# A change to a kernel

A Trainium2 kernel in raw Bass. Each change is traced through the code before it is run; then its result is given, and at the end why.

## The inputs

From the reference program:

~~~python
kernel_name = 'mk_decoder_postln_d1_seqx_r4_c9a954'
~~~

The reference program's inputs, by name, type and shape:

~~~text
x: float32 [32, 128, 512]
ctx_2048: float32 [32, 128, 512]
L0_attn_in_proj_w: float32 [2192, 512]
L0_attn_conv_w: float32 [1152, 4]
L0_attn_conv_b: float32 [1152]
L0_attn_dt_bias: float32 [16]
L0_attn_A_log: float32 [16]
L0_attn_D: float32 [16]
L0_attn_norm_w: float32 [1024]
L0_attn_out_proj_w: float32 [512, 1024]
L0_xattn_Wq: float32 [512, 512]
L0_xattn_bq: float32 [512]
L0_xattn_Wk: float32 [512, 512]
L0_xattn_bk: float32 [512]
L0_xattn_Wv: float32 [512, 512]
L0_xattn_bv: float32 [512]
L0_xattn_Wo: float32 [512, 512]
L0_xattn_bo: float32 [512]
L0_ffn_w_gate: float32 [2048, 512]
L0_ffn_w_up: float32 [2048, 512]
L0_ffn_w_down: float32 [512, 2048]
~~~

## The kernel

This version passes the check below. Parts that the changes do not touch are left out, as marked.

~~~python
from contextlib import ExitStack
import concourse.bass as bass
from concourse import mybir
ALU = mybir.AluOpType
ACT = mybir.ActivationFunctionType
F32 = mybir.dt.float32
F32R = mybir.dt.float32r
BF16 = mybir.dt.bfloat16
AX_X = mybir.AxisListType.X
P = 128
SEQ = 128
GROUP = 4
D = 512
KD = D // P
COLS = GROUP * SEQ
# ... lines 16 to 18 left out
TAPS = 4
HA, DA = 16, 32
FF = 2048
KF = FF // P
MAGIC = 12582912.0
LN_EPS, RMS_EPS, Q_EPS = 1e-5, 1e-6, 1e-5
class Chain:
    def __init__(self, eng, sem, per_group):
        self.eng, self.sem, self.per_group, self.g, self.n = eng, sem, per_group, 0, 0
# ... lines 28 to 50 left out
def mamba_phase(nc, x, x_t, w_in_t, conv_w, conv_b, dt_bias, a_log, d_skip, norm_w, w_out_t, x1):
# ... lines 52 to 64 left out
    FOR_NEXT = ("x", "dtp", "bc", "dt", "bct")
    ctx = ExitStack()
    with ctx:
        def sb(name, shape, dt=F32):
            return ctx.enter_context(nc.sbuf_tensor(name, shape, dt))
        def ps(name, shape):
            return ctx.enter_context(nc.psum_tensor(name, shape, F32))
        def sem(name):
            return ctx.enter_context(nc.semaphore(name))
# ... lines 74 to 83 left out
        ones, scrap, minus_half = (columns[:, i:i + 1] for i in range(3))
# ... lines 85 to 101 left out
        work = [ps(f"work{b}", [P, COLS]) for b in range(4)]
# ... lines 103 to 121 left out
        z_done, bc_taps_done, h_taps_done, gate_done, g_m_done, hdt_done, ss_done, resid_done = (
# ... lines 123 to 262 left out
        def _(act):
# ... lines 264 to 292 left out
            def bc(g, _):
# ... lines 294 to 296 left out
                for i in range(2):
                    act.activation(bc_t[:, i], bank_of[("bc", 0)][i * NS:(i + 1) * NS, :], ACT.Identity, bias=cb_bc[:, i:i + 1],
                                   scale=cw_bc[:, i, TAPS - 1:TAPS]).then_inc(bc_tap, 1)
# ... lines 300 to 307 left out
            def h(g, m):
# ... lines 309 to 314 left out
                act.activation(h_t[:, m], bank_of[("h", m)][:], ACT.Identity, bias=cb_h[:, m:m + 1],
                               scale=cw_h[:, m, TAPS - 1:TAPS]).then_inc(h_tap, 1)
# ... lines 317 to 342 left out
        def _(pe):
# ... lines 344 to 361 left out
            def project(g, kind, n, lo, m=P):
                bank = fill(g, is_last(g) and kind not in FOR_NEXT, kind, n)
# ... lines 364 to 374 left out
            def turn_dt(g, _):
                pe.wait_ge(read["dtp"], g + 1)
                bank = fill(g, False, "dt", 0)
# ... lines 378 to 391 left out
            def segments(g, n):
# ... lines 393 to 403 left out
                bank = fill(g, is_last(g), "cb", j)
                pe.matmul(bank[:, 0:SEQ], bc_t[:, 0, t], bc_t[:, 1, t], start=True, stop=True).then_inc(filled["cb"], 1)
            def turn(g, j):
                if j == 0:
                    pe.wait_ge(h_ready, g * ME + ME)
                for half in range(2):
                    bank = fill(g, is_last(g), "turn", 2 * j + half)
# ... lines 411 to 425 left out
            def square_sum(g, j):
                pe.wait_ge(sq_done, g * GROUP + j + 1)
                bank = fill(g, is_last(g), "ss", j)
# ... lines 429 to 431 left out
            def output(g, j):
# ... lines 433 to 436 left out
                bank = fill(g, is_last(g), "out", j)
# ... lines 438 to 444 left out
        def _(dve):
# ... lines 446 to 448 left out
            def time_steps(g, _):
# ... lines 450 to 466 left out
                own_dt.then_wait(dve.tensor_tensor(a[:], dt[:], bc16(neg_a[:]), ALU.mult))
                own_dt.then_wait(dve.tensor_scalar(a_hi[:].bitcast(F32R), a[:], 1.0, None, ALU.mult))
# ... lines 469 to 479 left out
            def silu(out, t, ready):
                dve.scalar_tensor_tensor(out, t, 1.0, out, ALU.add, ALU.mult).then_inc(ready, 1)
# ... lines 482 to 500 left out
            def gate(g, m):
                dve.wait_ge(gate_tanh, g * ME + m + 1)
                dve.scalar_tensor_tensor(gate_t[:, m], gate_t[:, m], 1.0, bank_of[("gate", m)][:], ALU.add,
                                         ALU.mult).then_inc(gate_done, 1)
            def c_dot_b(g, n):
# ... lines 506 to 510 left out
                dve.tensor_tensor(g_m[:], bank_of[("cb", j)][:, 0:SEQ], upto[:], ALU.mult).then_inc(g_m_done, 1)
            def turn(g, j):
                dve.wait_ge(y_filled1[j % 2], g * 2 + j // 2)
                for half in range(2):
                    wait_filled(dve, g, "turn", 2 * j + half)
                    hh = slice(half * HS // 2, (half + 1) * HS // 2)
                    dve.tensor_tensor(hdt[:, j % 2, hh, :], bank_of[("turn", 2 * j + half)][:].rearrange("p (h c) -> p h c", c=PS),
                                      dt[:, j, hh].unsqueeze(2).to_broadcast([P, HS // 2, PS]), ALU.mult).then_inc(hdt_done, 1)
            def decays(g, j):
                dve.wait_ge(g_m_done, g * GROUP + j + 1)
                for q in range(NQ):
                    dve.wait_ge(exp_done, (g * GROUP + j) * NQ + q + 1)
                    dve.tensor_tensor(decay[:, j % 2, q], decay[:, j % 2, q],
                                      g_m[:].unsqueeze(1).to_broadcast([P, QH, SEQ]), ALU.mult).then_inc(mt_done, 1)
# ... lines 525 to 537 left out
            def mean_square(g, j):
                wait_filled(dve, g, "ss", j)
                dve.wait_ge(resid_done, g * GROUP + j)
                dve.tensor_scalar(rms[:, 0:1], bank_of[("ss", j)][:, 0:1], 0.25 / E, RMS_EPS, ALU.mult, ALU.add).then_inc(ss_done, 1)
            def residual(g, j):
# ... lines 543 to 545 left out
                dve.scalar_tensor_tensor(xr[:, j % 2], bank_of[("out", j)][:], rms[:, 1:2], xr[:, j % 2, :], ALU.mult,
                                         ALU.add).then_inc(resid_done, 1)
                dve.wait_ge(resid_done, g * GROUP + j + 1)
                norm_stats(dve, own, scrap[:], xr[:, j % 2], stats[:], mean_var[:, j % 2]).then_inc(var_done, 1)
            def norm(g, j):
                dve.wait_ge(rstd_done, g * GROUP + j + 1)
                dve.tensor_scalar(xr[:, j % 2], xr[:, j % 2], mean_var[:, j % 2, 0:1], rstd[:, j % 2],
                                  ALU.subtract, ALU.mult).then_inc(x1_done, 1)
# ... lines 554 to 557 left out
            for t in (cw_h, cb_h, cw_bc, cb_bc, norm_col):
                dve.tensor_scalar(t[:], t[:], 0.5, None, ALU.mult).then_inc(halved, 1)
            dve.tensor_scalar(neg_a[:], neg_a[:], -1.0, None, ALU.mult).then_inc(halved, 1)
# ... lines 561 to 563 left out
            for m in range(ME):
                dve.tensor_scalar(w_out[:, m, :], w_out[:, m, :], norm_col[:, m:m + 1], None, ALU.mult).then_inc(w_out_scaled, 1)
# ... lines 566 to 568 left out
def attention_phase(nc, x1, ctx_t, wq_t, bq, wk_t, bk, wv_t, bv, wo_t, bo, x2, ffn):
    n_groups = x1.shape[0] // COLS
    TB = 2
    NB = SEQ // TB
    BQ = NB // 4
    RB = 16 * HA
    OUTSIDE = -1e30
    ctx = ExitStack()
    with ctx:
        def sb(name, shape, dt=F32):
            return ctx.enter_context(nc.sbuf_tensor(name, shape, dt))
        def ps(name, shape):
            return ctx.enter_context(nc.psum_tensor(name, shape, F32))
        def sem(name):
            return ctx.enter_context(nc.semaphore(name))
        w = {k: [sb(f"w_{k}_{part}", [P, KD, D], F32R) for part in ("hi", "lo")] for k in "kvq"}
        x1g, x1_t = sb("x1g", [P, GROUP, D]), [sb(f"x1_t_{part}", [P, KD, COLS], F32R) for part in ("hi", "lo")]
        proj = [sb(f"proj{b}", [P, KD, COLS]) for b in range(2)]
        heads = {"k": sb("heads_k", [P, HA, SEQ])}
        w["o"] = [sb(f"w_o_{part}", [P, KD, D], F32R) for part in ("hi", "lo")]
        bias = {k: sb(f"b_{k}", [P, KD]) for k in "kvq"}
        bo_bc = sb("bo_bc", [P, D])
# ... lines 591 to 595 left out
        xres = sb("xres", [P, GROUP, D])
        heads["v"] = sb("heads_v", [P, HA, SEQ])
        heads["q"] = sb("heads_q", [P, TB, HA, NB])
# ... lines 599 to 601 left out
        top, total, inv = sb("top", [P, NB]), sb("total", [P, NB]), sb("inv", [P, NB])
        attn = sb("attn", [P, HA, SEQ])
        r2 = sb("r2", [P, 2, D])
        stats, mean_var, rstd = sb("stats_b", [P, 6]), sb("mean_var_b", [P, 2, 2]), sb("rstd_b", [P, 2, 1])
        work = [ps(f"workb{b}", [P, COLS]) for b in range(4)]
# ... lines 607 to 613 left out
        consts, mask_ready = sem("consts_b"), sem("mask_ready")
# ... lines 615 to 617 left out
        regrouped = {k: sem(f"{k}_regrouped") for k in "kvq"}
        scores_done, masked, shifted, exped, inv_done, normed, turned, v_turned, pv_done, pv_read = (
            sem(n) for n in ("scores_done", "masked", "shifted", "exped", "inv_done", "normed", "turned", "v_turned",
                             "pv_done", "pv_read"))
        xres_ready, resid_done, var_done, rstd_done, x2_done, dve_own = (
# ... lines 623 to 626 left out
        shares = [(t, 4) for t in (*filled.values(), *evac.values(), masked, shifted, exped, inv_done, normed, turned,
                                   pv_read, resid_done, var_done, rstd_done, x2_done, ctx_hi, ctx_lo, x1_lo, attn_hi, attn_lo)]
        shares += [(t, RB) for t in regrouped.values()]
        shares += [(t, 1) for t in (scores_done, v_turned, pv_done, xres_ready)] + [(dve_own, DVE_STEPS)]
# ... lines 631 to 633 left out
        def split_weight(act, low, k):
            if act is not None:
                act.wait_ge(loaded_wb[k], 16)
            for c in range(KD):
                split(act, low, w[k][0][:, c], w[k][1][:, c], w_raw[k][:, c * D:(c + 1) * D], w_hi_b, w_lo_b,
                      "kvqo".index(k) * KD + c + 1)
        block = ctx.enter_context(nc.Block())
        def groups(eng, step):
            step(1, True, False)
            with eng.Fori(2, n_groups + 1) as g:
# ... lines 644 to 646 left out
        def _(sp):
            for semaphore, share in shares:
                sp.sem_inc(semaphore, share)
            for k, view in (("k", wk_t), ("v", wv_t), ("q", wq_t), ("o", wo_t)):
                sp.dma_start(w_raw[k].rearrange("p (k n) -> p k n", k=KD),
                             view.rearrange("(k p) n -> p k n", p=P)).then_inc(loaded_wb[k], 16)
            with nc.allow_non_contiguous_dma(reason="small per-channel constants"):
                for k, view in (("k", bk), ("v", bv), ("q", bq)):
# ... lines 655 to 664 stand in the diff
                        for j in range(GROUP):
                            to, of = slice(j * DA, (j + 1) * DA), slice(i * DA, (i + 1) * DA)
                            if k == "q":
                                dst, part = heads[k][to].rearrange("d a h b -> d (a h) b")[:, i::4, :], q_parts[of, j]
                            else:
                                dst, part = heads[k][to, i::4, :], src[of, :, j * SEQ:(j + 1) * SEQ]
                            sp.dma_start(dst, part).then_inc(regrouped[k], 16)
                if now:
                    sp.wait_ge(scores_done, g)
                    regroup("k", proj[0])
                    sp.wait_ge(v_turned, g)
                    regroup("v", proj[1])
                if before:
                    sp.wait_ge(pv_read, (g - 1) * 4 + 4)
                    if now:
                        sp.wait_ge(ctx_lo, g * 4 + 4)
                    for j in range(GROUP):
                        for i in range(GROUP):
                            sp.dma_start(raw_t[i * DA:(i + 1) * DA, :, j * SEQ:(j + 1) * SEQ],
                                         attn[j * DA:(j + 1) * DA, i::4, :]).then_inc(attn_arrived[j], 16)
                if now:
                    regroup("q", proj[0])
                if before:
                    for j in range(GROUP):
                        sp.wait_ge(x2_done, (g - 1) * GROUP + j + 1)
                        sp.dma_start(x2.rearrange("(n p) d -> p n d", p=P)[:, bass.ds((g - 2) * GROUP + j, 1), :],
                                     r2[:, j % 2:j % 2 + 1, :]).then_inc(x2_stored[j % 2], 16)
            groups(sp, step)
            for b in range(2):
# ... lines 694 to 699 stand in the diff
            pool.affine_select(out=identb[:], in_=identb[:], compare_op=ALU.not_equal, fill=1.0, base=0,
                               pattern=[[-1, P]], channel_multiplier=1).then_inc(consts, 1)
# ... lines 702 to 704 left out
            def step(g, now, before, more=True):
                if now:
                    pool.wait_ge(filled["t"], g * 4)
                    pool.dma_start(x1g[:], x1.rearrange("(n p) d -> p n d", p=P)[:, bass.ds((g - 1) * GROUP, GROUP), :]).then_inc(loaded_x1, 16)
                if before:
                    p = g - 1
                    pool.wait_ge(resid_done, p * 4)
                    pool.dma_start(xres[:], x1.rearrange("(n p) d -> p n d", p=P)[:, bass.ds((p - 1) * GROUP, GROUP), :]).then_inc(loaded_xres, 16)
                    for r in range(4):
                        b = slice(r * BQ, (r + 1) * BQ)
                        pool.wait_ge(inv_done, p * 4 + r + 1)
                        pool.tensor_tensor(prob[:, b], prob[:, b], inv[:, b].unsqueeze(2).to_broadcast([P, BQ, HA * TB]),
                                           ALU.mult).then_inc(normed, 1)
                    pool.wait_ge(loaded_b, 16 * 4)
                    pool.wait_ge(loaded_xres, p * 16)
                    pool.tensor_tensor(xres[:], xres[:], bo_bc[:].unsqueeze(1).to_broadcast([P, GROUP, D]),
                                       ALU.add).then_inc(xres_ready, 1)
# ... lines 722 to 724 left out
                if now and more:
# ... lines 726 to 734 left out
            pool.wait_ge(consts, 3)
# ... lines 736 to 742 left out
        def _(act):
            split_weight(act, None, "k")
            def step(g, now, before):
                def project(k, m, dst):
                    act.wait_ge(filled[k], g * 4 + m + 1)
                    dst, src = dst[:, m], work[m][:]
                    if k == "q":
                        dst, src = q_out[:, :, :, m, :], src.rearrange("p (j a b) -> p j a b", j=GROUP, a=TB)
                    act.activation(dst, src, ACT.Identity, bias=bias[k][:, m:m + 1]).then_inc(evac[k], 1)
# ... lines 752 to 755 left out
                if now:
# ... lines 757 to 763 left out
                            split_weight(act, None, k)
                        act.wait_ge(loaded_b, 16 * 4)
# ... lines 766 to 779 stand in the diff
                    act.wait_ge(regrouped["v"], g * RB)
                    for m in range(KD):
                        project("v", m, proj[1])
                    act.wait_ge(filled["q"], g * 4)
                    for k in range(KD):
                        act.wait_ge(filled["t"], g * 4 + k + 1)
                        act.activation(x1_t[0][:, k], work[k][:], ACT.Copy).then_inc(evac["t"], 1)
# ... lines 787 to 793 left out
                if now:
                    act.wait_ge(regrouped["k"], g * RB + RB)
                for m in range(KD):
                    if before and m >= 2:
                        attention(2 * m - 4)
                    if now:
# ... lines 800 to 807 stand in the diff
            pe.wait_ge(consts, 3)
            q_blocks = heads["q"][:].rearrange("p a h b -> p (a h) b")
            k_blocks = heads["k"][:].rearrange("p h (a b) -> p a h b", a=TB)
# ... lines 811 to 816 left out
            def step(g, now, before):
                def project(k, src, last, value):
                    for m in range(KD):
                        if last is not None:
                            pe.wait_ge(last, value + m + 1)
                        for c in range(KD):
                            mm = matmul3(pe, work[m][:], [t[:, c, m * P:(m + 1) * P] for t in w[k]],
                                         [t[:, c, :] for t in src], c == 0, c == KD - 1)
                        mm.then_inc(filled[k], 1)
                if now:
                    pe.wait_ge(ctx_lo, g * 4 + 4)
                    if before:
                        pe.wait_ge(resid_done, (g - 2) * 4 + 4)
# ... lines 830 to 836 left out
                    for k in range(KD):
                        pe.wait_ge(evac["v"], g * 4 + k + 1)
# ... lines 839 to 844 stand in the diff
                    pe.wait_ge(turned, (g - 1) * 4 + 4)
                    pe.sem_inc(pairs_begun, 1)
# ... lines 847 to 852 stand in the diff
                        pe.wait_ge(w_lo_b, 4 * KD)
                    project("q", x1_t, x1_lo, g * 4)
                if before:
# ... lines 856 to 861 stand in the diff
                                         [t[:, c, :] for t in w["o"]], c == 0, c == KD - 1)
                        mm.then_inc(filled["o"], 1)
                if now:
                    pe.wait_ge(pv_read, g * 4)
                    pe.wait_ge(regrouped["k"], g * RB + RB)
                    pe.wait_ge(regrouped["q"], g * RB + RB)
# ... lines 868 to 870 left out
                    mm.then_inc(scores_done, 1)
            groups(pe, step)
        @block.vector
        def _(dve):
            dve.wait_ge(consts, 3)
            dve.tensor_reduce(own_half[:], identb[:].rearrange("p (j a h) -> p a j h", a=TB, h=HA), mybir.AxisListType.XY, ALU.add).then_inc(mask_ready, 1)
            dve.wait_ge(mask_ready, 1)
            dve.tensor_scalar(pair_mask[:], own_half[:].unsqueeze(2).to_broadcast([P, TB, HA]), 1.0, -OUTSIDE, ALU.subtract,
                              ALU.mult).then_inc(mask_ready, 1)
# ... lines 880 to 882 left out
            def step(g, now, before):
                p = g - 1
                if now:
# ... lines 886 to 890 left out
                if before:
                    chain = Chain(dve, dve_own, DVE_STEPS)
                    chain.group(p)
                    dve.wait_ge(scores_done, p + 1)
                    dve.wait_ge(turned, p * 4)
                    for r in range(4):
                        b = slice(r * BQ, (r + 1) * BQ)
                        dve.tensor_tensor(prob[:, b], pair[r][:], mask_bc, ALU.add).then_inc(masked, 1)
                        dve.wait_ge(masked, p * 4 + r + 1)
                        chain.then_wait(dve.tensor_reduce(top[:, b], prob[:, b], AX_X, ALU.max))
                        dve.tensor_tensor(prob[:, b], prob[:, b], top[:, b].unsqueeze(2).to_broadcast([P, BQ, HA * TB]),
                                          ALU.subtract).then_inc(shifted, 1)
                    for r in range(4):
# ... lines 904 to 906 left out
                        chain.then_wait(dve.tensor_reduce(total[:, b], prob[:, b], AX_X, ALU.add))
                        dve.reciprocal(inv[:, b], total[:, b]).then_inc(inv_done, 1)
                    dve.wait_ge(pv_done, p)
                    for r in range(4):
# ... lines 911 to 916 stand in the diff
                        split(None, dve, x1_t[0][:, k], x1_t[1][:, k], work[k][:], evac["t"], x1_lo, g * 4 + k + 1)
                    dve.wait_ge(regrouped["v"], g * RB + RB)
                    dve.wait_ge(pv_done, p + 1)
                    dve.transpose(v_rows[:], heads["v"][:].rearrange("p h (a b) -> p b a h", a=TB)).then_inc(v_turned, 1)
                if before:
                    def norm(j):
                        dve.wait_ge(rstd_done, p * GROUP + j + 1)
                        dve.tensor_scalar(r2[:, j % 2, :], r2[:, j % 2], mean_var[:, j % 2, 0:1], rstd[:, j % 2],
                                          ALU.subtract, ALU.mult).then_inc(x2_done, 1)
                    dve.wait_ge(xres_ready, p + 1)
                    for j in range(GROUP):
# ... lines 928 to 930 left out
                        dve.tensor_tensor(r2[:, j % 2], work[j][:], xres[:, j], ALU.add).then_inc(resid_done, 1)
                        dve.wait_ge(resid_done, p * 4 + j + 1)
# ... lines 933 to 938 stand in the diff
class FfnWeights:
    PIECE = 2048
# ... lines 941 to 960 stand in the diff
    LEVELS = 127.0
    ctx = ExitStack()
    with ctx:
        def sb(name, shape, dt=F32):
            return ctx.enter_context(nc.sbuf_tensor(name, shape, dt))
        def ps(name, shape):
            return ctx.enter_context(nc.psum_tensor(name, shape, F32))
        def sem(name):
            return ctx.enter_context(nc.semaphore(name))
        sb("raw_space", [P, 3, 4, ffn.PIECE])
        tern = [sb(f"tern_{k}", [P, 4, ffn.PIECE], BF16) for k in "gud"]
        w_gate = tern[0][:].rearrange("p a b -> p (a b)").rearrange("p (k n) -> p k n", k=KD)
        w_up = tern[1][:].rearrange("p a b -> p (a b)").rearrange("p (k n) -> p k n", k=KD)
        w_down = tern[2][:].rearrange("p a b -> p (a b)").rearrange("p (k n) -> p k n", k=KF)
        raw_gu = [r[:].rearrange("p a b -> p (a b)").rearrange("p (k n) -> p k n", k=KD) for r in ffn.raw[0:2]]
# ... lines 976 to 983 stand in the diff
        sh = sb("sh", [P, 2, 5])
        xv = sb("xv", [P, D])
        xq_t = sb("xq_t", [P, KD, SEQ], BF16)
        gate = sb("gate", [P, 2, 512])
        u, v = sb("u", [P, NF, 512]), sb("v", [P, KF, P])
        hq_t = sb("hq_t", [P, KF, SEQ], BF16)
        r3 = sb("r3", [P, 2, D])
        stats, mean_var, rstd = sb("stats_c", [P, 6]), sb("mean_var_c", [P, 2, 2]), sb("rstd_c", [P, 2, 1])
        out_tile = sb("out_tile", [P, 2, D])
        minus_magic = sb("minus_magic", [P, 1])
        gate_ps = [ps(f"gate_ps{b}", [P, 512]) for b in range(2)]
# ... lines 995 to 1003 stand in the diff
        v_done, turn_filled, hq_done, down_filled = (sem(n) for n in ("v_done", "turn_filled", "hq_done", "down_filled"))
        resid_done, var_done, rstd_done, out_done = (
# ... lines 1006 to 1010 left out
        shares = [(t, T) for t in (xv_done, xturn_filled, xq_done, sx_done, v_done, down_filled, resid_done, var_done,
                                   rstd_done, out_done)]
# ... lines 1013 to 1023 stand in the diff
                step(GROUP + j, 1, j, j == 0, False)
            with eng.Fori(2, n_groups) as g:
# ... lines 1026 to 1031 left out
        def _(sp):
            for semaphore, share in shares:
                sp.sem_inc(semaphore, share)
            with sp.Fori(1, n_groups + 1) as g:
                for j in range(GROUP):
                    sp.wait_ge(resid_done, (g - 1) * GROUP + j + 1)
                    sp.dma_start(x2s[:, j:j + 1, :], x2.rearrange("(n p) d -> p n d", p=P)[:, bass.ds((g - 1) * GROUP + j, 1), :]).then_inc(loaded_x2[j], 16)
# ... lines 1039 to 1056 stand in the diff
                    pool.wait_ge(var_done, n + 1)
                    pool.tensor_tensor(rstd[:, j % 2], mean_var[:, j % 2, 1:2], minus_half_c[:], ALU.pow).then_inc(rstd_done, 1)
                    pool.wait_ge(out_done, n + 1)
                    pool.dma_start(out.rearrange("(n p) d -> p n d", p=P)[:, bass.ds((g - 1) * GROUP + j, 1), :],
                                   out_tile[:, j % 2:j % 2 + 1, :]).then_inc(out_stored[j % 2], 16)
            for b in range(2):
# ... lines 1063 to 1077 stand in the diff
                act.wait_ge(xturn_filled, n + 1)
                act.activation(xq_t[:].rearrange("p k t -> p (k t)"), xturn_ps[:], ACT.Identity, bias=minus_magic[:]).then_inc(xq_done, 1)
            def quantised_h(n, quarters):
                act.wait_ge(down_filled, n)
                for q in quarters:
                    act.wait_ge(turn_filled, n * NF + q + 1)
                    act.activation(hq_t[:, q * 4:q * 4 + 4, :].rearrange("p k t -> p (k t)"), turn_ps[q % 2][:], ACT.Identity,
                                   bias=minus_magic[:]).then_inc(hq_done, 1)
            def step(n, g, j, first, last):
# ... lines 1087 to 1093 stand in the diff
                if not first:
                    quantised_h(n - 1, range(2))
                if not last:
                    quantised_x(n + 1)
# ... lines 1098 to 1112 stand in the diff
                for k in range(KD):
                    mm = pe.transpose(xturn_ps[:, k * P:(k + 1) * P], xv[:, k * P:(k + 1) * P], identc[:])
                mm.then_inc(xturn_filled, 1)
            def turn_v(n, q):
                pe.wait_ge(v_done, n + 1)
                pe.wait_ge(hq_done, n * NF + q - 1)
# ... lines 1119 to 1121 left out
            def down(n, q):
                if q == 0:
                    pe.wait_ge(resid_done, n)
                pe.wait_ge(hq_done, n * NF + q + 1)
                for i in range(4):
                    k = 4 * q + i
                    mm = pe.matmul(down_ps[:], hq_t[:, k, :], w_down[:, k, :], start=(k == 0), stop=(k == KF - 1))
                if q == NF - 1:
                    mm.then_inc(down_filled, 1)
            def finish(n, between):
# ... lines 1132 to 1134 left out
                for q in range(2, NF):
                    turn_v(n, q)
                    down(n, q - 2)
                for q in range(NF - 2, NF):
                    down(n, q)
            def step(n, g, j, first, last):
                pe.wait_ge(xq_done, n + 1)
# ... lines 1142 to 1148 stand in the diff
                    mm.then_inc(gate_filled, 1)
                    pe.wait_ge(u_done, n * NF + f - 1)
# ... lines 1151 to 1153 left out
                def next_x():
                    if not last:
# ... lines 1156 to 1180 stand in the diff
                s = sx[:, j % 2]
                dve.wait_ge(loaded_x2[j], g * 16 + 16)
                own.then_wait(dve.tensor_reduce(s[:, 0:1], x2s[:, j], AX_X, ALU.max, apply_absolute_value=True))
                own.then_wait(dve.tensor_scalar(s[:, 1:2], s[:, 0:1], Q_EPS, 1.0 / LEVELS, ALU.max, ALU.mult))
                own.then_wait(dve.reciprocal(s[:, 2:3], s[:, 1:2]))
                dve.wait_ge(xturn_filled, n)
                dve.tensor_scalar(xv[:], x2s[:, j], s[:, 2:3], MAGIC, ALU.mult, ALU.add).then_inc(xv_done, 1)
                dve.wait_ge(sig_done, (n - 1) * NF)
                dve.tensor_scalar(s[:, 3:5], w_scale[:, 0:2], s[:, 1:2], None, ALU.mult).then_inc(sx_done, 1)
                own.end()
            def quantise_h(n, j):
# ... lines 1192 to 1194 left out
                own.then_wait(dve.tensor_reduce(s[:, 0:1], u[:].rearrange("p f c -> p (f c)"), AX_X, ALU.max,
                                                apply_absolute_value=True))
                own.then_wait(dve.tensor_scalar(s[:, 0:1], s[:, 0:1], t[:, 4:5], Q_EPS, ALU.mult, ALU.max))
                own.then_wait(dve.tensor_scalar(s[:, 1:2], s[:, 0:1], 1.0 / LEVELS, None, ALU.mult))
                own.then_wait(dve.reciprocal(s[:, 2:3], s[:, 1:2]))
                own.then_wait(dve.tensor_scalar(s[:, 3:4], s[:, 2:3], t[:, 4:5], None, ALU.mult))
                dve.wait_ge(turn_filled, n * NF)
                dve.tensor_scalar(v[:].rearrange("p a b -> p (a b)"), u[:].rearrange("p f c -> p (f c)"), s[:, 3:4], MAGIC,
                                  ALU.mult, ALU.add).then_inc(v_done, 1)
                own.then_wait(dve.tensor_scalar(s[:, 4:5], s[:, 1:2], w_scale[:, 2:3], None, ALU.mult))
                own.end()
            def residual(n, j):
# ... lines 1207 to 1210 left out
                dve.scalar_tensor_tensor(r3[:, j % 2], down_ps[:], sh[:, j % 2, 4:5], x2s[:, j], ALU.mult, ALU.add).then_inc(resid_done, 1)
                dve.wait_ge(resid_done, n + 1)
                norm_stats(dve, own, scrap[:], r3[:, j % 2], stats[:], mean_var[:, j % 2]).then_inc(var_done, 1)
                own.end()
            def norm(n, g, j):
# ... lines 1216 to 1219 left out
                dve.tensor_scalar(out_tile[:, j % 2, :], r3[:, j % 2], mean_var[:, j % 2, 0:1], rstd[:, j % 2],
                                  ALU.subtract, ALU.mult).then_inc(out_done, 1)
            def step(n, g, j, first, last):
# ... lines 1223 to 1229 stand in the diff
                    dve.tensor_tensor(u[:, f], gate[:, f % 2], up_ps[f % 2][:], ALU.mult).then_inc(u_done, 1)
                    if f == 0 and not last:
                        quantise_x(n + 1, g if j < GROUP - 1 else g + 1, (j + 1) % GROUP)
                    if f == 1 and begun:
                        residual(n - 2, (j + 2) % GROUP)
                    if f == 2 and begun:
# ... lines 1236 to 1247 stand in the diff
        "ctx_2048_t", "L0_xattn_Wq_t", "L0_xattn_bq", "L0_xattn_Wk_t", "L0_xattn_bk", "L0_xattn_Wv_t", "L0_xattn_bv",
        "L0_xattn_Wo_t", "L0_xattn_bo", "L0_ffn_w_gate_t", "L0_ffn_w_up_t", "L0_ffn_w_down_t"]
def decoder_layer(nc, *args):
    mamba_ins, attn_ins, ffn_ins, out = args[0:10], args[10:19], args[19:22], args[22]
    tokens = mamba_ins[0].shape[0]
    x1 = nc.dram_tensor("x1", [tokens, D], F32, kind="Internal").ap()
    x2 = nc.dram_tensor("x2", [tokens, D], F32, kind="Internal").ap()
    mamba_phase(nc, *mamba_ins, x1)
    with ExitStack() as stack:
        ffn = FfnWeights(nc, stack, *ffn_ins)
        attention_phase(nc, x1, *attn_ins, x2, ffn)
        ffn_phase(nc, x2, ffn, out)
def kernel(**inputs):
# ... lines 1261 to 1266 left out
    for n in ("x", "ctx_2048"):
        full[n] = full[n].reshape(-1, D)
# ... lines 1269 to 1281 left out
~~~

## The check

Each version is built for the chip and then run in the instruction-level simulator with its race detector on. The run must end, and the outputs must be finite and agree with the reference within bounds. A version can fail by a data race, a semaphore race, a deadlock, NaN or inf, wrong values, a read of memory that it has not written, or a refusal by the build. The simulator fills memory that was never written with NaN and refuses most reads of bytes that still belong to an earlier tile.

## Change 1, to the kernel above

~~~diff
--- before.py
+++ after.py
@@ -655,10 +655,6 @@
                     sp.dma_start(bias[k][:], view.rearrange("(m p) -> p m", p=P)).then_inc(loaded_b, 16)
                 sp.dma_start(bo_bc[:], bo.partition_broadcast(P)).then_inc(loaded_b, 16)
             def step(g, now, before):
-                if not now:
-                    sp.wait_ge(scores_done, g)
-                    sp.wait_ge(v_turned, g)
-                    ffn.load(sp)
                 def regroup(k, src):
                     sp.wait_ge(evac[k], g * 4 + 4)
                     for i in range(GROUP):
@@ -694,6 +690,7 @@
                 sp.wait_ge(x2_stored[b], (n_groups + 1) * 32)
         @block.gpsimd
         def _(pool):
+            pool.memset(ffn.ones[:], 1.0).then_inc(ffn.ones_set, 1)
             pool.memset(minus_half_b[:], -0.5).then_inc(consts, 1)
             pool.memset(identb[:], 0.0).then_inc(consts, 1)
             pool.wait_ge(consts, 2)
@@ -766,14 +763,23 @@
                     act.wait_ge(regrouped["q"], g * RB)
                     for m in range(2):
                         project("k", m, proj[0])
+                magnitudes = heads["v"][:].rearrange("p h s -> p (h s)")
+                if not now:
+                    act.wait_ge(regrouped["q"], g * RB)
+                    ffn.load(act, 0)
+                    ffn.load(act, 1)
+                    act.wait_ge(scores_done, g)
+                    act.wait_ge(v_turned, g)
+                    ffn.load(act, 2)
+                    ffn.sum_magnitudes(act, 0, magnitudes)
                 if before:
                     for r in range(4):
                         b = slice(r * BQ, (r + 1) * BQ)
                         act.wait_ge(shifted, (g - 1) * 4 + r + 1)
                         act.activation(prob[:, b], prob[:, b], ACT.Exp).then_inc(exped, 1)
                 if not now:
-                    for i in range(2):
-                        ffn.sum_magnitudes(act, i, heads["q"][:].rearrange("p a h b -> p (a h b)"))
+                    for i in (1, 2):
+                        ffn.sum_magnitudes(act, i, magnitudes)
                 if now:
                     for m in range(2, KD):
                         project("k", m, proj[0])
@@ -800,8 +806,6 @@
                         project("q", m, proj[0])
                     if before and m >= 2:
                         attention(2 * m - 3)
-                if not now:
-                    ffn.sum_magnitudes(act, 2, heads["q"][:].rearrange("p a h b -> p (a h b)"))
             groups(act, step)
         @block.tensor
         def _(pe):
@@ -839,6 +843,8 @@
                         for j in range(GROUP):
                             mm = pe.transpose(work[k][:, j * SEQ:(j + 1) * SEQ], x1g[:, j, k * P:(k + 1) * P], identb[:])
                         mm.then_inc(filled["t"], 1)
+                if not now:
+                    ffn.total(pe, 0, work[0][:, 0:4])
                 if before:
                     pe.wait_ge(masked, (g - 1) * 4 + 4)
                     pe.wait_ge(v_turned, (g - 1) + 1)
@@ -847,6 +853,9 @@
                     for rows, r, i, b in blocks():
                         mm = pe.matmul(pair[r][rows, i, :], v_rows[rows, b, :], prob_t[rows, b, :], start=True, stop=True)
                     mm.then_inc(pv_done, 1)
+                if not now:
+                    for i in (1, 2):
+                        ffn.total(pe, i, work[i][:, 0:4])
                 if now:
                     pe.wait_ge(x1_lo, g * 4 + 4)
                     if not before:
@@ -856,6 +865,8 @@
                     for j in range(GROUP):
                         if now:
                             pe.wait_ge(evac["q"], g * 4 + j + 1)
+                        else:
+                            pe.wait_ge(ffn.scales, 9)
                         pe.wait_ge(attn_lo, (g - 1) * 4 + j + 1)
                         for c in range(KD):
                             mm = matmul3(pe, work[j][:], [t[:, c, j * SEQ:(j + 1) * SEQ] for t in in_t],
@@ -911,6 +922,14 @@
                         b = slice(r * BQ, (r + 1) * BQ)
                         dve.wait_ge(normed, p * 4 + r + 1)
                         dve.transpose(prob_t[:, b], prob[:, b]).then_inc(turned, 1)
+                if not now:
+                    ffn.scale(dve, 0, work[0][:, 0:4])
+                    for a in range(4):
+                        ffn.round(dve, 0, a)
+                    for i in (1, 2):
+                        ffn.scale(dve, i, work[i][:, 0:4])
+                    for a in range(4):
+                        ffn.round(dve, 1, a)
                 if now:
                     dve.wait_ge(filled["q"], g * 4)
                     for k in range(KD):
@@ -933,6 +952,8 @@
                         norm_stats(dve, chain, scrap[:], r2[:, j % 2], stats[:], mean_var[:, j % 2]).then_inc(var_done, 1)
                         if j >= 1:
                             norm(j - 1)
+                        if not now:
+                            ffn.round(dve, 2, j)
                     norm(GROUP - 1)
                     chain.end()
             groups(dve, step)
@@ -941,20 +962,40 @@
     def __init__(self, nc, stack, wg_t, wu_t, wd_t):
         self.views = (wg_t, wu_t, wd_t)
         self.abs_sum = stack.enter_context(nc.sbuf_tensor("abs_sum", [P, 3, 4], F32))
+        self.ones, self.scale_of, self.inv_of = (stack.enter_context(nc.sbuf_tensor(n, [P, w], F32)) for n, w in
+                                                 (("ones_sq", P), ("w_scale", 3), ("w_inv", 3)))
         self.loaded = [stack.enter_context(nc.semaphore(f"loaded_{k}")) for k in "gud"]
-        self.summed = stack.enter_context(nc.semaphore("summed"))
+        self.ones_set, self.summed, self.totals, self.scales, self.clipped, self.rounded = (
+            stack.enter_context(nc.semaphore(n)) for n in ("ones_set", "summed", "totals", "scales", "clipped", "rounded"))
         with ExitStack() as first:
             self.raw = [first.enter_context(nc.sbuf_tensor(f"raw_{k}", [P, 4, self.PIECE], F32)) for k in "gud"]
-    def load(self, sp):
-        for raw, view, loaded, n in zip(self.raw, self.views, self.loaded, (KD, KD, KF)):
-            sp.dma_start(raw[:].rearrange("p a b -> p (a b)").rearrange("p (k n) -> p k n", k=n),
-                         view.rearrange("(k p) n -> p k n", p=P)).then_inc(loaded, 16)
+    def load(self, eng, i):
+        eng.dma_start(self.raw[i][:].rearrange("p a b -> p (a b)").rearrange("p (k n) -> p k n", k=(KD, KD, KF)[i]),
+                      self.views[i].rearrange("(k p) n -> p k n", p=P)).then_inc(self.loaded[i], 16)
     def sum_magnitudes(self, act, i, magnitudes):
         act.wait_ge(self.loaded[i], 16)
         for a in range(4):
             if i + a:
                 act.wait_ge(self.summed, 4 * i + a)
             act.activation(magnitudes, self.raw[i][:, a], ACT.Abs, accum_out=self.abs_sum[:, i, a:a + 1]).then_inc(self.summed, 1)
+    def total(self, pe, i, bank):
+        pe.wait_ge(self.ones_set, 1)
+        pe.wait_ge(self.summed, 4 * i + 4)
+        pe.matmul(bank, self.ones[:], self.abs_sum[:, i], start=True, stop=True).then_inc(self.totals, 1)
+    def scale(self, dve, i, bank):
+        s = self.scale_of[:, i:i + 1]
+        dve.wait_ge(self.totals, i + 1)
+        dve.tensor_reduce(s, bank, AX_X, ALU.add).then_inc(self.scales, 1)
+        dve.wait_ge(self.scales, 3 * i + 1)
+        dve.tensor_scalar(s, s, 1.0 / (D * FF), Q_EPS, ALU.mult, ALU.add).then_inc(self.scales, 1)
+        dve.wait_ge(self.scales, 3 * i + 2)
+        dve.reciprocal(self.inv_of[:, i:i + 1], s).then_inc(self.scales, 1)
+        dve.wait_ge(self.scales, 3 * i + 3)
+    def round(self, dve, i, a):
+        piece = self.raw[i][:, a]
+        dve.tensor_scalar(piece, piece, self.inv_of[:, i:i + 1], 1.0, ALU.mult, ALU.min).then_inc(self.clipped, 1)
+        dve.wait_ge(self.clipped, 4 * i + a + 1)
+        dve.tensor_scalar(piece, piece, -1.0, MAGIC, ALU.max, ALU.add).then_inc(self.rounded, 1)
 def ffn_phase(nc, x2, ffn, out):
     n_groups = x2.shape[0] // COLS
     NF = FF // 512
@@ -976,8 +1017,7 @@
         gu_pieces = [[(r[:, :, f * 512:(f + 1) * 512], t[:, :, f * 512:(f + 1) * 512]) for r, t in zip(raw_gu, (w_gate, w_up))]
                      for f in range(NF)]
         down_pieces = [(ffn.raw[2][:, a], tern[2][:, a]) for a in range(4)]
-        ones_sq = sb("ones_sq", [P, P])
-        w_scale, w_inv = sb("w_scale", [P, 3]), sb("w_inv", [P, 3])
+        w_scale = ffn.scale_of
         identc, minus_half_c, scrap = sb("identc", [P, P]), sb("minus_half_c", [P, 1]), sb("scrap_c", [P, 1])
         x2s = sb("x2s", [P, GROUP, D])
         sx = sb("sx", [P, 2, 5])
@@ -995,9 +1035,8 @@
         up_ps = [ps(f"up_ps{b}", [P, 512]) for b in range(2)]
         turn_ps = [ps(f"turn_ps{b}", [P, 512]) for b in range(2)]
         xturn_ps, down_ps = ps("xturn_ps", [P, 512]), ps("down_ps", [P, D])
-        consts, totals, scales = sem("consts_c"), sem("totals"), sem("scales")
-        clipped, shifted, ternary = sem("clipped"), sem("shifted_w"), sem("ternary")
-        down_clipped, down_shifted = sem("down_clipped"), sem("down_shifted")
+        consts = sem("consts_c")
+        ternary_a, ternary_b = sem("ternary_a"), sem("ternary_b")
         loaded_x2 = [sem(f"loaded_x2_{j}") for j in range(GROUP)]
         xv_done, xturn_filled, xq_done, sx_done = (sem(n) for n in ("xv_done", "xturn_filled", "xq_done", "sx_done"))
         gate_filled, up_filled, sig_done, u_done = (sem(n) for n in ("gate_filled", "up_filled", "sig_done", "u_done"))
@@ -1013,11 +1052,6 @@
         shares += [(t, T * NF) for t in (gate_filled, up_filled, sig_done, u_done, turn_filled, hq_done)]
         shares += [(x_own, T * DVE_X), (u_own, T * DVE_U), (r_own, T * DVE_R)]
         shares += [(t, 16) for t in loaded_x2]
-        def clip(eng, piece, i, done):
-            eng.tensor_scalar(piece, piece, w_inv[:, i:i + 1], 1.0, ALU.mult, ALU.min).then_inc(done, 1)
-        def shift(eng, piece, clip_done, n, done):
-            eng.wait_ge(clip_done, n)
-            eng.tensor_scalar(piece, piece, -1.0, MAGIC, ALU.max, ALU.add).then_inc(done, 1)
         block = ctx.enter_context(nc.Block())
         def tiles(eng, step, end):
             for j in range(GROUP):
@@ -1039,18 +1073,12 @@
         @block.gpsimd
         def _(pool):
             pool.memset(minus_half_c[:], -0.5).then_inc(consts, 1)
-            pool.memset(ones_sq[:], 1.0).then_inc(consts, 1)
             pool.memset(minus_magic[:], -MAGIC).then_inc(consts, 1)
             pool.memset(identc[:], 0.0).then_inc(consts, 1)
-            pool.wait_ge(consts, 4)
+            pool.wait_ge(consts, 3)
             pool.affine_select(out=identc[:], in_=identc[:], compare_op=ALU.not_equal, fill=1.0, base=0,
                                pattern=[[-1, P]], channel_multiplier=1).then_inc(consts, 1)
-            pool.wait_ge(consts, 5)
-            pool.wait_ge(scales, 3)
-            for a in range(4):
-                clip(pool, down_pieces[a][0], 2, down_clipped)
-            for a in range(4):
-                shift(pool, down_pieces[a][0], down_clipped, a + 1, down_shifted)
+            pool.wait_ge(consts, 4)
             with pool.Fori(1, n_groups + 1) as g:
                 for j in range(GROUP):
                     n = g * GROUP + j
@@ -1063,15 +1091,10 @@
                 pool.wait_ge(out_stored[b], n_groups * 32)
         @block.scalar
         def _(act):
-            act.wait_ge(consts, 5)
-            def ternary_gu(f):
-                for i, (r, t) in enumerate(gu_pieces[f]):
-                    act.wait_ge(shifted, 2 * f + i + 1)
-                    act.activation(t, r, ACT.Identity, bias=minus_magic[:]).then_inc(ternary, 1)
-            def ternary_down():
-                for a, (r, t) in enumerate(down_pieces):
-                    act.wait_ge(down_shifted, a + 1)
-                    act.activation(t, r, ACT.Identity, bias=minus_magic[:]).then_inc(ternary, 1)
+            act.wait_ge(consts, 4)
+            act.wait_ge(ffn.rounded, 12)
+            def ternary(piece):
+                act.activation(piece[1], piece[0], ACT.Identity, bias=minus_magic[:]).then_inc(ternary_a, 1)
             def quantised_x(n):
                 act.wait_ge(gate_filled, n * NF)
                 act.wait_ge(up_filled, n * NF)
@@ -1087,7 +1110,7 @@
                 act.wait_ge(sx_done, n + 1)
                 for f in range(NF):
                     if first and f + 1 < NF:
-                        ternary_gu(f + 1)
+                        ternary(gu_pieces[f + 1][0])
                     act.wait_ge(gate_filled, n * NF + f + 1)
                     act.wait_ge(u_done, n * NF + f - 1)
                     act.activation(gate[:, f % 2], gate_ps[f % 2][:], ACT.Sigmoid, scale=sx[:, j % 2, 3:4]).then_inc(sig_done, 1)
@@ -1098,15 +1121,14 @@
                 if not first:
                     quantised_h(n - 1, range(2, NF))
                 else:
-                    ternary_down()
+                    for piece in down_pieces[0::2]:
+                        ternary(piece)
+            ternary(gu_pieces[0][0])
             quantised_x(GROUP)
-            ternary_gu(0)
             tiles(act, step, lambda n: quantised_h(n - 1, range(NF)))
         @block.tensor
         def _(pe):
-            pe.wait_ge(consts, 5)
-            pe.wait_ge(ffn.summed, 12)
-            pe.matmul(down_ps[:, 0:12], ones_sq[:], ffn.abs_sum[:].rearrange("p i a -> p (i a)"), start=True, stop=True).then_inc(totals, 1)
+            pe.wait_ge(consts, 4)
             def turn_x(n):
                 pe.wait_ge(xv_done, n + 1)
                 pe.wait_ge(xq_done, n)
@@ -1142,7 +1164,8 @@
                 for f in range(NF):
                     cols = slice(f * 512, (f + 1) * 512)
                     if first:
-                        pe.wait_ge(ternary, 2 * f + 2)
+                        pe.wait_ge(ternary_a, f + 1)
+                        pe.wait_ge(ternary_b, f + 1)
                     pe.wait_ge(sig_done, n * NF + f - 1)
                     for k in range(KD):
                         mm = pe.matmul(gate_ps[f % 2][:], xq_t[:, k, :], w_gate[:, k, cols], start=(k == 0), stop=(k == KD - 1))
@@ -1156,25 +1179,17 @@
                         turn_x(n + 1)
                 if first:
                     next_x()
-                    pe.wait_ge(ternary, 12)
+                    pe.wait_ge(ternary_a, NF + 2)
+                    pe.wait_ge(ternary_b, NF + 2)
                 else:
                     finish(n - 1, next_x)
             turn_x(GROUP)
             tiles(pe, step, lambda n: finish(n - 1, lambda: None))
         @block.vector
         def _(dve):
-            dve.wait_ge(totals, 1)
-            dve.tensor_reduce(w_scale[:], down_ps[:, 0:12].rearrange("p (i a) -> p i a", a=4), AX_X, ALU.add).then_inc(scales, 1)
-            dve.wait_ge(scales, 1)
-            dve.tensor_scalar(w_scale[:], w_scale[:], 1.0 / (D * FF), Q_EPS, ALU.mult, ALU.add).then_inc(scales, 1)
-            dve.wait_ge(scales, 2)
-            dve.reciprocal(w_inv[:], w_scale[:]).then_inc(scales, 1)
-            dve.wait_ge(scales, 3)
-            def quantise_gu(f):
-                for i in range(2):
-                    clip(dve, gu_pieces[f][i][0], i, clipped)
-                for i in range(2):
-                    shift(dve, gu_pieces[f][i][0], clipped, 2 * f + i + 1, shifted)
+            dve.wait_ge(ffn.rounded, 12)
+            def ternary(piece):
+                dve.tensor_scalar(piece[1], piece[0], -MAGIC, None, ALU.add).then_inc(ternary_b, 1)
             def quantise_x(n, g, j):
                 own = Chain(dve, x_own, DVE_X)
                 own.group(n)
@@ -1223,7 +1238,7 @@
                 begun = not isinstance(n, int) or n >= GROUP + 2
                 for f in range(NF):
                     if first and f + 1 < NF:
-                        quantise_gu(f + 1)
+                        ternary(gu_pieces[f + 1][1])
                     dve.wait_ge(sig_done, n * NF + f + 1)
                     dve.wait_ge(up_filled, n * NF + f + 1)
                     dve.wait_ge(v_done, n)
@@ -1236,12 +1251,15 @@
                         norm(n - 2, g if j >= 2 else g - 1, (j + 2) % GROUP)
                 dve.wait_ge(u_done, n * NF + NF)
                 quantise_h(n, j)
+                if first:
+                    for piece in down_pieces[1::2]:
+                        ternary(piece)
             def end(n):
                 for j in (GROUP - 2, GROUP - 1):
                     residual(n - GROUP + j, j)
                     norm(n - GROUP + j, n_groups, j)
             quantise_x(GROUP, 1, 0)
-            quantise_gu(0)
+            ternary(gu_pieces[0][1])
             tiles(dve, step, end)
 _INS = ["x", "x_t", "L0_attn_in_proj_w_t", "L0_attn_conv_w", "L0_attn_conv_b", "L0_attn_dt_bias", "L0_attn_A_log",
         "L0_attn_D", "L0_attn_norm_w", "L0_attn_out_proj_w_t",
~~~

### Trace

1. The diff, in order.
   - SP loses the last-step block with its waits on `scores_done` and `v_turned` and `ffn.load(sp)`.
   - Pool gains a memset of `ffn.ones`.
   - ACT gains the three loads and `sum_magnitudes` with scratch in `heads["v"]`; the late sums into `heads["q"]` go.
   - PE gains `ffn.total` into `work[0..2][:, 0:4]` and a wait `ffn.scales >= 9`.
   - DVE gains `ffn.scale` and `ffn.round`.
   - `FfnWeights` gains ones, scale and inverse tensors and five semaphores.
   - The FFN phase loses its ones, totals, clip and shift; `consts` drops from 5 to 4; `ternary` splits into `ternary_a` (ACT) and `ternary_b` (DVE).

2. Bytes under `raw`. The raw tensors are freed at once, so the attention tensors lie over them. `w` for k, v, q is 6 x 8 KiB, `x1g` 8, `x1_t` 16, `proj` 16, `heads_k` 8: 96 KiB. Hence raw[0] covers w_k and w_v, raw[1] covers w_q, `x1g` and x1_t hi, and raw[2] covers x1_t lo, both `proj` and `heads_k`.

3. Are loads 0 and 1 early? In the last step g = n_groups + 1, and `act.wait_ge(regrouped["q"], g * RB)` with the initial share RB=256 means all n_groups rounds of 16 DMAs x 16. The q regroup follows `evac["q"]`, which follows the q matmuls, which follow the transposes of `x1g` and the `x1_lo` waits. Every reader of raw[0] and raw[1] bytes precedes that. Pool reloads `x1g` only under `if now`. A full DMA count is what the Trainium skill demands for landed data, and the full multiple is awaited. Closed.

4. Load 2 additionally waits `scores_done >= g` and `v_turned >= g` (share 1, so the last group). `scores_done` covers reads of `heads_k`; `v_turned` follows DVE's wait on `regrouped["v"]`, covering proj[1]; proj[0] is covered by the q regroup. Closed by those two waits.

5. Scratch in `heads["v"]`: 16 x 128 = 2048 elements, equal to PIECE. Its last reader is `dve.transpose(v_rows[:], heads["v"]...)`, which increments `v_turned`, awaited before the first sum. Later sums wait `summed` at 4*i+a: 1..3, then 4 for i=1, a=0, up to 11. The order holds with the Exp block between.

6. SP's removed waits. What else did they protect? SP's next action is the copy of `attn` into `raw_t`, after `pv_read >= (g-1)*4+4`. That value needs the last group's PV, which needs `v_turned` and `masked`. DVE's `masked` increments of the last step come after its earlier-step work, and ACT's earlier splits precede its Exp. Nothing is lost.

7. PE writes `work[0]` before its wait on `masked`. Could DVE still be reading `work[0]` in step n_groups at `dve.tensor_tensor(r2[:, j % 2], work[j][:], xres[:, j], ADD)`? The usual wait `resid_done, (g - 2) * 4 + 4` sits under `if now`, so it is skipped here. `v_turned` does not help, since it is issued before that read in the DVE stream.

8. Another chain must be sought. PE's output projection in step n_groups waits `attn_lo` for j = 0..3 before each bank. In the printed scheme ACT makes the hi part in `attention(j)`; the line that makes the low part is left out. The DVE lines 928-930 at the head of the j loop are left out; the only sensible place for a per-j low split is there. On that reading, DVE's `attn_lo` for j=1 follows residual j=0 and the printed `dve.wait_ge(resid_done, p * 4 + j + 1)`. PE awaits `attn_lo` j=1 before projection j=1, ahead of `total(0)` in its own stream, so the `work[0]` read is ordered. The deciding line itself is not printed, so a little doubt remains.

9. `total(1)` and `total(2)` come after PE's `masked` wait of the last step; DVE issues those masks after all residuals of the previous step and their `resid_done` waits. So `work[1]` and `work[2]` are free. The earlier q contents were evacuated before the q regroup, which ACT awaited before `summed`.

10. Reuse by the final projection: `pe.wait_ge(ffn.scales, 9)` before `work[j]`. Each scale makes three increments, the first being the reduce of the bank; 9 means all three banks read. The Trainium skill warns that TensorE and VectorE on one bank collide; the handovers from `total` to `scale` and from `scale` to the final projection are awaited through `totals` and `scales`.

11. Deadlock in the last step? ACT: loads, sum 0, Exp (needs `shifted`), sums 1 and 2. DVE: masks, shifts, totals, `turned`, then scale 0. PE: total 0 (needs `summed` 4), PV (needs `turned`), totals 1 and 2 (need 8 and 12). No DVE step before `turned` needs a total, and ACT's sums need only its own DMAs. `total` also needs `ones_set`, Pool's first instruction. DVE's scale 1 waits totals 2, reached after PV. The cycle does not exist.

12. Same-engine hazards on DVE. The Trainium skill says a dependent Vector read needs a semaphore. In `scale` for i=2: waits 7, 8, 9 follow each write. In `round`, `clipped` runs 4*i+a+1: 1..4, 5..8, then 9..12 at j=0..3, matching issue order. raw[i] is rounded only after `totals >= i+1`, hence after ACT's sums of that tensor. The `[P, 1]` inverse is awaited at 3*i+3.

13. Operands: the total is `ones` [128,128] against `abs_sum[:, i]` [128,4], output [128,4] FP32 in one bank. Dividing the four-piece sum by D*FF gives the same mean as before. `MAGIC`, `KD`, `KF`, `Q_EPS` are module names; the ones are written by the memset under their new name.

14. FFN phase. `consts`: three Pool writes, then affine_select, giving 4; PE and ACT await 4. ACT and DVE await `rounded` 12 = 3 x 4. ternary_a: gate 0 gives 1, f=0..2 give 2..4, down pieces 0 and 2 give 6 = NF+2. ternary_b does likewise with up and pieces 1 and 3. PE awaits f+1 of each, then NF+2 of each, after `next_x`, so ACT's `quantised_x(n + 1)` is not blocked. DVE writes down pieces after `quantise_h`, which needs no later PE work. Both forms subtract MAGIC from exact FP32 values.

15. Space: the attention phase grows by 512 + 24 bytes; the full sum cannot be formed from the printed lines. The FFN phase only has these moved.

16. Weighing: everything visible is awaited with matching counts. The riskiest new access is PE's early write of `work[0]`, ordered by `attn_lo` through DVE's `resid_done` wait, on a partly unprinted line. The forecast is that the version passes, with a race on `work[0]` as the main alternative.

Verdict before the run: it passes the check (chance of passing: 80 in 100).

### Result

The version failed with a data race.

~~~text
PsumBankConflict: PSUM bank conflict (core 0): PE WRITE(workb0) and the earlier DVE READ(workb0) both use PSUM bank 0, partitions 0-31, and nothing orders them: the earlier instruction is DVE instruction #1589 and engine PE is only synchronized with DVE instructions through #1588.
Prior Instruction I-5364 : DVE TensorTensor wait:S[o_filled_b]>=R[DVE_tmp_5264] out=[dt.float32@r2_set:[[1024, 128], [1, 512]]] in=[dt.float32@workb0_set:[[512, 128], [1, 512]], dt.float32@xres_set:[[2048, 128], [1, 512]]] op=AluOpType.add  update:S[resid_done_b]++1
Current Instruction I-4852 :  PE Matmult wait:S[summed]>=4 out=[dt.float32@workb0_set:[[512, 128], [1, 4]]] in=[dt.float32@abs_sum_set:[[12, 128], [1, 4]], dt.float32@ones_sq_set:[[128, 128], [1, 128]]] start_tensor_calc=True stop_tensor_calc=True tile_size=(128, 128) tile_position=(0, 0)  update:S[totals]++1
~~~

## Trying a fix

Step 7 found it: `workb0` is written by PE I-4852 (waits `summed` >= 4) over residual read I-5364, DVE #1589. PE knows DVE only through #1588, so step 8's `attn_lo` chain fails. The added `ffn.total(pe, 0, ...)` needs the previous step's `resid_done`; totals 1 and 2 have `masked`.

~~~diff
--- before.py
+++ after.py
@@ -845,4 +845,5 @@
                         mm.then_inc(filled["t"], 1)
                 if not now:
+                    pe.wait_ge(resid_done, (g - 2) * 4 + 4)
                     ffn.total(pe, 0, work[0][:, 0:4])
                 if before:
~~~

With the share of 4, `(g - 2) * 4 + 4` counts every residual through the step before the last, so I-5364 finishes before `total` writes. Those residuals need only PE work already issued, and the last step's come after this wait, so neither deadlock nor semaphore race is expected. No bytes are added. The remaining risk is a second fault hidden by the first, in the early loads or the rewritten `ternary` handover; the counts there match. Chance of passing: 88 in 100.

The patched version passed the check.

The run confirms that the added wait orders the `work[0]` write and that the first fault hid no second one the check finds; the patched version was not run on a chip. It cures the fault and keeps the change. The bank needs only residual j = 0, for which `(g - 2) * 4 + 1` would be enough by count, untried; waiting for all four also orders the write after residuals 1 to 3, which read other banks. Placing `ffn.total(pe, 0, ...)` after the `masked` wait, as totals 1 and 2 are, would also order it by the printed lines, untried.

## Why change 1 failed

The deciding rule, from the message and the Trainium skill's PSUM page, is that two engines on one bank and quadrant must be ordered. By that page an overlap on a chip raises an error and corrupts reads; whether timing would produce one was not run. Before the change, the last step's first PE write to `work` followed `pe.wait_ge(masked, (g - 1) * 4 + 4)`, which DVE reaches only after the residuals of the step before.

The trace in hindsight. Step 7 asked the right question and noted that the `resid_done` wait is skipped. Step 8 then closed it with an assumed order: "the only sensible place for a per-j low split is there". No printed line puts the `attn_lo` increments after the j = 0 residual, and the message denies it, since PE had waited for all four `attn_lo` values and still was not synchronized with that read.

The printed code gave the warning. From g = 3 on, each step with both flags follows a step whose output projection made the same `attn_lo` waits in PE's stream, and it still carries `pe.wait_ge(resid_done, (g - 2) * 4 + 4)` before PE refills `work`. Tracing `summed` back leads to `v_turned`, which DVE issues before the residuals, and leaves no printed order.

Step 16 repeated the assumption as the ordering of the riskiest access, and its "everything visible is awaited with matching counts" is false for the same pair. Step 9 holds: `total(1)` and `total(2)` stand after the `masked` wait, and the patched version leaves them unchanged.

To carry over. When a change puts a new PSUM write into a peeled last step ahead of that step's usual waits, check whether the guard for the bank's last reader sits under a condition that is false there, and find a printed wait that covers that reader.
